# A change to a kernel

A Trainium2 kernel in raw Bass. Each change is traced through the code before it is run; then its result is given, and at the end why.

## The inputs

From the reference program:

~~~python
kernel_name = 'mk_conv_attn_hybrid_d2_conv_nchw384_r2_3d1904'
~~~

The reference program's inputs, by name, type and shape:

~~~text
x: float32 [16, 192, 32, 32]
L0_conv_ln_g: float32 [192, 32, 32]
L0_conv_ln_b: float32 [192, 32, 32]
L0_conv_wq_p: float32 [8, 24, 24]
L0_conv_bq_p: float32 [8, 24]
L0_conv_wq_d: float32 [192, 1, 3, 3]
L0_conv_bq_d: float32 [192]
L0_conv_wk_p: float32 [8, 24, 24]
L0_conv_bk_p: float32 [8, 24]
L0_conv_wk_d: float32 [192, 1, 3, 3]
L0_conv_bk_d: float32 [192]
L0_conv_wv_p: float32 [8, 24, 24]
L0_conv_bv_p: float32 [8, 24]
L0_conv_wv_d: float32 [192, 1, 3, 3]
L0_conv_bv_d: float32 [192]
L0_conv_alpha: float32 [8]
L0_conv_w_f: float32 [192, 192]
L0_conv_b_f: float32 [192]
L1_attn_W_qkv: float32 [576, 192]
L1_attn_W_proj: float32 [192, 192]
L1_attn_b_proj: float32 [192]
L1_ffn_gate_w: float32 [192, 4]
L1_ffn_gate_b: float32 [4]
L1_ffn_w1: float32 [4, 192, 768]
L1_ffn_b1: float32 [4, 768]
L1_ffn_w2: float32 [4, 768, 192]
L1_ffn_b2: float32 [4, 192]
~~~

## The kernel

This version passes the check below. Parts that the changes do not touch are left out, as marked.

~~~python
from contextlib import ExitStack
import concourse.bass as bass
from concourse import mybir
F32 = mybir.dt.float32
F32R = mybir.dt.float32r
BF16 = mybir.dt.bfloat16
I32 = mybir.dt.int32
U32 = mybir.dt.uint32
ALU = mybir.AluOpType
ACT = mybir.ActivationFunctionType
AX = mybir.AxisListType.X
NEG = -3.0e38
P = 128
BANK = 512
def hybrid_block_kernel(nc, x, ln_g, ln_b, conv_w, conv_bias_row, conv_taps, conv_bias, alpha_rows, w_f_t, b_f,
                        w_qkv_a, w_qkv_b, w_proj, w_proj_t, b_proj, gate_w_a, gate_w_b, gate_b, w1_a, w1_b, b1_t,
                        w2, b2, out):
    B, C, SH, SW = x.shape
    N = SH * SW
    NC = N // P
# ... lines 21 to 31 left out
    H, D = 6, C // 6
    PAIR_GROUPS = 3
    SCALE = float(D) ** -0.5
# ... lines 35 to 37 left out
    CB = C - P
    CE = C + E
    QC = N // BANK
    TPC = BANK // P
    PAIRS = NH // 2
    W = 32
    ROUNDS = [(kind, n) for f in range(2) for kind, n in (("pair", 2 * f), ("pair", 2 * f + 1), ("values", f))]
    NR = len(ROUNDS)
    assert (N, C, CB, QC, HC * NH) == (1024, 192, 64, 2, C) and KROWS[0] <= P
    NBLK = 2 * B * N // BANK + E - 1
    OPENED = 2 * N // BANK
# ... lines 49 to 51 left out
    BL = J + C
    EARLY = 5
    FRONT = EARLY + E
    FRONT_COL = NBLK + 1
# ... lines 56 to 64 stand in the diff
        place = [0]
        def at(name, shape, dt, offset):
            return nc.alloc_sbuf_tensor_at(name, shape, dt, offset=base + offset)
        def size(shape, dt):
# ... lines 69 to 72 left out
        def sb(name, shape, dt=F32):
            t = at(name, shape, dt, place[0])
            place[0] += size(shape, dt)
            return t
        def sb_split(name, shape):
            hi = sb(name + "_hi", shape, F32R)
            src = at(name + "_src", shape, F32, place[0])
# ... lines 80 to 85 left out
        x_sb = at("x_sb", [HALF, 2, N], F32, 2 * (PAIRS - 1) * RING)
        lng = at("lng", [HALF, 2, N], F32, 2 * PAIRS * RING)
        lnb = at("lnb", [HALF, 2, N], F32, 2 * PAIRS * RING + 4 * 2 * N)
        assert 2 * PAIRS * RING + 2 * 4 * 2 * N <= place[0]
        ident = sb("ident", [P, P])
        slot = sb("slot", [P, 2, B * NC], U32)
        share = sb("share", [P, 2, B * NC])
        U = place[0]
        wconv = [sb(f"wconv{s}", [P, NH, 3 * W]) for s in range(2)]
        wb_all = at("wb_all", [P, E, BL], F32, U)
        TAB = U + size([P, E, BL], F32)
        tab = at("tab", [1, TABLE], I32, TAB)
        assert TAB + size([1, TABLE], I32) <= place[0]
        wqa_hi, wqa_lo, wqa_src = sb_split("wqkv_a", [P, 3 * C])
        wqb_hi, wqb_lo, wqb_src = sb_split("wqkv_b", [P, 3 * C])
        wf_t = sb("wf_t", [2 * W, PAIRS, CE])
# ... lines 102 to 114 left out
        block_mask = sb("block_mask", [P, 2 * W])
        ones_avg = sb("ones_avg", [HALF, HALF])
        earlier = sb("earlier", [P, P])
        ones128 = sb("ones128", [P, P])
        before = sb("before", [P, E, E])
# ... lines 120 to 125 stand in the diff
        lm = sb("lm", [P, 2, 2 * W])
        mix = sb("mix", [P, 2, CE])
        sm = sb("sm", [P, 8])
# ... lines 129 to 131 left out
        tmv2 = sb("tmv2", [P, NC, 2])
        rstd2 = sb("rstd2", [P, 2, NC])
# ... lines 134 to 141 left out
        t_sb = sb("t_sb", [P, NC, CE])
        xn = at("xn", [HALF, 2, N], F32, place[0])
        v_sb = at("v_sb", [P, NC, C], F32, place[0])
        norm_sb = at("norm_sb", [P, 2 * P], F32, place[0] + 4 * NC * C)
        aT = at("aT", [P, 2 * P], F32, place[0] + 4 * NC * C + 4 * 2 * P)
        place[0] += 4 * 2 * N
        book_at = place[0]
# ... lines 149 to 159 left out
        is_open, at_place = book("is_open", [FRONT, E]), book("at_place", [FRONT, FRONT])
        front_key, front_rank = book("front_key", [FRONT]), book("front_rank", [FRONT])
        front = book("front", [2 * FRONT])
        assert booked[0] <= place[0]
        R_T = place[0]
        T0 = sb("T0_hi", [P, N], F32R)
        T1 = sb("T1", [P, N], F32R)
        T2 = sb("T2_lo", [P, N], F32R)
        NP = 3
        p_sb = [at(f"p_sb{n}", [P, N], F32, R_T + 4096 * n) for n in range(NP)]
        R = place[0]
        K = 1024
# ... lines 172 to 178 stand in the diff
            routed_at[0] += size([P] + shape, F32)
            return t
        gs, gx, gate, chosen, rank = (rt(name, [NC, E]) for name in "gs gx gate chosen rank".split())
        gcmp, geq = rt("gcmp", [NC, E, E]), rt("geq", [NC, E, E])
        ahead_of = at("ahead_of", [P, NC, E, NC], F32, routed_at[0] - 2 * 4 * NC * E * E)
        gsum, rowsum = rt("gsum", [NC, 4]), rt("rowsum", [E])
# ... lines 185 to 191 stand in the diff
        QKl = at("QKl", [P, 3, N], F32R, R + 60 * K)
        vp = at("vp", [P, 2, N], F32, R + 54 * K)
        PT = [at(f"PT{h}", [P, NC, P], F32, R + (48 + 4 * h) * K) for h in range(H)]
        A_END = R + 72 * K
        assert base + A_END <= nc.sbuf_usable_end, (base + A_END, nc.sbuf_usable_end)
        wp_src = [at(f"wp_src{i}", [P, C], F32, R + 65 * K + 768 * i) for i in range(4)]
        bp_src = at("bp_src", [P, 2], F32, R + 69 * K)
        bp_row = at("bp_row", [P, 2, P], F32, R + 70 * K)
        bpb = at("bpb", [P, C], F32, R + 71 * K)
        wtap = [at(f"wtap{s}", [P, NH, CM], F32, R + 54 * K + 3 * K * s) for s in range(2)]
        mask_wide = at("mask_wide", [P, P], F32, R + 68 * K)
# ... lines 203 to 220 stand in the diff
        g_lo = sb("g_lo", [P, 2, BANK], F32R)
        y_sb2 = [sb(f"y_rows{n}", [P, TPC, C]) for n in range(2)]
        got = [sb(f"got{n}", [P, TPC, 2, C]) for n in range(2)]
# ... lines 224 to 226 left out
        assert base + place[0] <= nc.sbuf_usable_end, (base + place[0], nc.sbuf_usable_end)
        cur_early = at("cur_early", [P, 4 * W1L], F32R, place[0] - 2 * 4 * (BANK + BANK))
        assert place[0] - 2 * 4 * (BANK + BANK) + 4 * 4 * W1L <= A_END
        ctx.enter_context(nc.sbuf_tensor("whole_map", [P, max(A_END, place[0]) // 4], F32))
        ps = ctx.enter_context(nc.psum_tensor("ps", [P, 8 * BANK], F32))
        def bank(b, n=1):
            return ps[:, b * BANK:(b + n) * BANK]
        def sem(name):
            return ctx.enter_context(nc.semaphore(name))
        def sems(text):
            return map(sem, text.split())
        conv_ps, qkT_ps, logit_ps, attnT_ps, mix_ps, y_ps = sems("conv_ps qkT_ps logit_ps attnT_ps mix_ps y_ps")
        lnT_ps, qk_ps, v_ps, s_ps, pT_ps, pv_ps, norm_ps, o_ps, stat_ps, count_ps = sems(
            "lnT_ps qk_ps v_ps s_ps pT_ps pv_ps norm_ps o_ps stat_ps count_ps")
        conv_sb, e_sb, mix_sb, T_hi, qk_hi, v_done, exp_sb, PT_act, norm_cp, gexp_sb = sems(
            "conv_sb e_sb mix_sb T_hi qk_hi v_done exp_sb PT_act norm_cp gexp_sb")
        chain, qkT_sb, qkT_sb2, lm_sb, attn_sb, attnT_sb, y_sb, veps, xhat_sb, T_lo, qk_lo, mx_sb, PT_dve, linv_sb, at_sb, o_sb = sems(
            "chain qkT_sb qkT_sb2 lm_sb attn_sb attnT_sb y_sb veps xhat_sb T_lo qk_lo mx_sb PT_dve linv_sb at_sb o_sb")
        xtwice_sb = sem("xtwice_sb")
        veps2, xhat2_sb, gsub, rowsum_sb, count_sb, slot_sb, table_sb = sems(
            "veps2 xhat2_sb gsub rowsum_sb count_sb slot_sb table_sb")
        xstat, img_veps, xg_sb, xn_sb, xn_flat, wide_sb, rstd_sb, rstd2_sb, tb_sb, img_rstd = sems(
            "xstat img_veps xg_sb xn_sb xn_flat wide_sb rstd_sb rstd2_sb tb_sb img_rstd")
        ring_ld = [sem(f"ring_ld{p}") for p in range(PAIRS)]
        WAVES = [(0, 2 * P), (2 * P, BANK), (BANK, N)]
        key_ld = [[sem(f"key_ld{w}_{j}") for j in range(2)] for w in range(3)]
        query_ld = [[sem(f"query_ld{w}_{j}") for j in range(2)] for w in range(3)]
        x_ld, t_st, sent, cleared, dram_written = sems("x_ld t_st sent cleared dram_written")
        scr_w = [sem(f"scr_w{h}") for h in range(2)]
        w_ld = {k: sem("w_ld_" + k) for k in "conv small proj qkv ln mask gate zero w1a w1b w2 bias".split()}
# ... lines 257 to 268 stand in the diff
        got_ld = [sem(f"got_ld{n}") for n in range(2)]
        tt_ld = [sem(f"tt_ld{n}") for n in range(2)]
        out_st = [sem(f"out_st{n}") for n in range(2)]
        block = ctx.enter_context(nc.Block())
        def rows_of(i):
            return xhat2_at[i + 1 == B]
# ... lines 275 to 282 left out
        def last_opened(i):
            return min(OPENED * (i + 1) + E - 1, NBLK) - 1
# ... lines 285 to 299 left out
        def clear_blocks(sp, i):
            for r in range(last_opened(i - 1) + 1 if i else 0, last_opened(i) + 1):
                sp.dma_start(routed[BANK * r:BANK * (r + 1), :], zero_rows[:, :]).then_inc(cleared, 16)
# ... lines 303 to 306 left out
        def load_queries(queue, w, j, r, part):
            cols, half = slice(*WAVES[w]), WAVES[w][0] // BANK
            inside_half = slice(WAVES[w][0] - BANK * half, WAVES[w][1] - BANK * half)
            queue.dma_start(QS[D * r:D * (r + 1), half, j:H:2, inside_half].bitcast(F32),
# ... lines 311 to 337 left out
        def newly_scored():
            ahead, with_unit, n = [0, 1, 2], [], 3
            for m in range(NU):
                mine = []
                while n < NU and n <= m + (2 if wide_unit(n) else 3):
                    mine.append(n)
                    n += 1
                with_unit.append(mine)
# ... lines 346 to 348 left out
        class Passage:
# ... lines 350 to 362 left out
            def done(self, n, eng):
# ... lines 364 to 386 left out
        UNITS = [(i, c) for i in range(B) for c in range(QC)]
        def finish_block(u):
            i, c = UNITS[u]
            return max(OPENED * (i + 1) + E - 1, FRONT) + 2 + c
# ... lines 391 to 394 left out
        UNIT_OF = {finish_block(u): u for u in range(len(UNITS))}
# ... lines 396 to 402 left out
        LATE = 7
        LATE_USES = []
# ... lines 405 to 413 left out
        def _(sp):
# ... lines 415 to 442 left out
            sp.dma_start(zero_rows.rearrange("(p k) c -> p (k c)", k=TPC), zeros[:, :]).then_inc(w_ld["zero"], 16)
            sp.wait_ge(w_ld["zero"], 16)
            clear_blocks(sp, 0)
            for i in range(B):
                if i:
                    sp.wait_ge(o_sb, NC * i)
                    sp.dma_start(tokens[i - 1], t_sb[:, :, 0:C]).then_inc(t_st, 16)
# ... lines 450 to 469 left out
                if i:
                    sp.wait_ge(sent, SENT * i)
# ... lines 472 to 489 left out
            def block_rows_of(what, r):
                if r >= FRONT:
                    return what[BANK * r:BANK * (r + 1), :]
                col = FRONT_COL + FRONT + r
                row = sp.value_load(tab[0:1, col:col + 1], min_val=0, max_val=BANK * (FRONT - 1))
                return what[bass.ds(row, BANK), :]
            def load_weights(r):
                expert = sp.value_load(tab[0:1, expert_col(r):expert_col(r) + 1], min_val=0, max_val=E - 1)
                if r >= 2:
                    sp.wait_ge(up_ps, J * (r - 1))
                sp.dma_start(weights_of(r)[:, :].bitcast(F32), w_all[:, bass.ds(expert, 1), 0:4 * W1L].rearrange("p e f -> p (e f)").bitcast(F32)
                             ).then_inc(cur_ld[r % 2], 16)
# ... lines 502 to 521 stand in the diff
                sp.wait_ge(outs_sb, 2 * u + 1)
                sp.dma_start(o_img[0:P, :], outs_a[u % 2][:, :]).then_inc(out_st[u % 2], 16)
                sp.wait_ge(outs_sb, 2 * u + 2)
                sp.dma_start(o_img[P:C, :], outs_b[u % 2][:, :]).then_inc(out_st[u % 2], 16)
            sp.wait_ge(front_sb, 1)
            sp.wait_ge(sent, SENT * (B - 1))
# ... lines 528 to 534 left out
                load_block(r)
            sp.wait_ge(o_sb, NC * B)
            sp.dma_start(tokens[B - 1], t_sb[:, :, 0:C]).then_inc(t_st, 16)
            for r in range(NBLK):
# ... lines 539 to 567 stand in the diff
            g.memset(wconv[0][:, :, :], 0.0)
            g.memset(wconv[1][:, :, :], 0.0)
            g.memset(wtap[0][:, :, :], 0.0)
            g.memset(wtap[1][:, :, :], 0.0)
# ... lines 572 to 582 left out
            g.memset(zeros[:, :], 0.0)
# ... lines 584 to 588 left out
            g.memset(ident[:, :], 0.0)
            g.memset(ident_bf[:, :], 0.0)
            g.memset(held[:, :], 0.0)
            g.memset(nblk[:, :, :], 0.0)
# ... lines 593 to 598 stand in the diff
                g.affine_select(out=m[:, :], in_=m[:, :], compare_op=ALU.not_equal, fill=1.0, base=0,
                                pattern=[[-1, P]], channel_multiplier=1)
            g.affine_select(out=keep_q[:, :], in_=keep_q[:, :], compare_op=ALU.is_ge, fill=NEG, base=0,
                            pattern=[[-1, P]], channel_multiplier=1)
            g.affine_select(out=earlier[:, :], in_=earlier[:, :], compare_op=ALU.is_ge, fill=0.0, base=-1,
                            pattern=[[1, P]], channel_multiplier=-1)
            g.affine_select(out=before[:, :, :], in_=before[:, :, :], compare_op=ALU.is_ge, fill=1.0, base=0,
                            pattern=[[-1, E], [1, E]], channel_multiplier=0)
            g.affine_select(out=before_k[:, :, :], in_=before_k[:, :, :], compare_op=ALU.is_ge, fill=1.0, base=0,
                            pattern=[[-1, NC], [1, NC]], channel_multiplier=0)
            bm = mask_wide[:, :].rearrange("p (h c) -> p h c", c=W)
            g.affine_select(out=bm, in_=bm, compare_op=ALU.is_ge, fill=NEG, base=0,
                            pattern=[[-W, P // W], [0, W]], channel_multiplier=1).then_inc(setup_pool, 1)
            pool.wait_ge(setup_pool, 6)
            g.affine_select(out=bm, in_=bm, compare_op=ALU.is_ge, fill=NEG, base=W - 1,
                            pattern=[[W, P // W], [0, W]], channel_multiplier=-1).then_inc(mask_rows, 1)
            pool.wait_ge(mask_rows, 1)
            g.affine_select(out=bm, in_=bm, compare_op=ALU.is_ge, fill=NEG, base=HC - 1,
                            pattern=[[0, P // W], [-1, W]], channel_multiplier=0).then_inc(setup_pool, 1)
            pool.wait_ge(setup_pool, 7)
            pool.wait_ge(img_rstd, 1)
            g.iota(order_r[TP, :], [[1, NBLK]], base=0, channel_multiplier=0, allow_small_or_imprecise_dtypes=True)
            g.memset(d_expert[TP, 1:E], 1.0)
            g.memset(d_expert[TP, 0:1], float(1 - E))
            g.memset(tab_f[TP, :], float(E - 1)).then_inc(setup_pool, 1)
# ... lines 624 to 628 left out
            def token_rstd2(i, j):
                pool.wait_ge(veps2, 2 * i + j + 1)
                ch = slice(TPC * j, TPC * (j + 1))
                g.tensor_tensor(rstd2[:, 1, ch], rstd2[:, 0, ch], minus_half[:, 0:TPC], ALU.pow).then_inc(rstd2_sb, 1)
# ... lines 633 to 640 left out
            def split_weights(hi, lo, src, last=False):
                g.tensor_copy(hi, src).then_inc(w_hi, 1)
                halves[0] += 1
                pool.wait_ge(w_hi, halves[0])
# ... lines 645 to 654 left out
            def split_behind(qc):
# ... lines 656 to 665 left out
                    split_first(1, 1)
                    split_second(1)
                if qc in (5, 6):
# ... lines 669 to 684 stand in the diff
                g.tensor_tensor(t_sb[:, ch, :], t_sb[:, ch, :],
                                b2p_bc[:, :].unsqueeze(1).to_broadcast([P, TPC, CE]), ALU.add).then_inc(tb_sb, 1)
# ... lines 687 to 699 stand in the diff
                    load_queries(g, 0, j, 2, QKh)
                pool.wait_ge(qk_lo, NQ * i + PAIR_GROUPS)
# ... lines 702 to 708 stand in the diff
                    if qc == 0:
                        output_bias(i, 1)
                    if qc == 2 and i + 1 < B:
# ... lines 712 to 718 left out
            def copy_biases(r):
                expert = pool.value_load(tab[0:1, expert_col(r):expert_col(r) + 1], min_val=0, max_val=E - 1)
                if r >= 2:
# ... lines 722 to 761 stand in the diff
            links = [0]
            def link(ins):
                links[0] += 1
                ins.then_inc(chain, 1)
                dve.wait_ge(chain, links[0])
# ... lines 767 to 774 left out
            def deviation(i, at_bank):
# ... lines 776 to 779 left out
                link(v.tensor_tensor(img[:, 2:3], img[:, 1:2], img[:, 1:2], ALU.mult))
# ... lines 781 to 784 left out
            def gain(i, h):
                if i == 0 and h == 0:
                    dve.wait_ge(w_ld["ln"], 32)
                v.scalar_tensor_tensor(out=x_sb[:, h, :], in0=x_sb[:, h, :], scalar=img[:, 0:1],
                                       in1=lng[:, h, :], op0=ALU.subtract, op1=ALU.mult).then_inc(xg_sb, 1)
            def shift(i, h):
# ... lines 791 to 797 left out
                rows = lambda a: a.rearrange("p (a b) -> p a b", b=SW)
                v.scalar_tensor_tensor(out=interior(h), in0=rows(x_sb[:, h, :]), scalar=img[:, 5:6],
                                       in1=rows(lnb[:, h, :]), op0=ALU.mult, op1=ALU.add).then_inc(xn_sb, 1)
# ... lines 801 to 812 left out
            v.tensor_tensor(block_mask[:, :], mask_wide[:, 0:2 * W], mask_wide[:, 2 * W:P], ALU.max)
            v.tensor_copy(ident_r[:, :], ident[:, :]).then_inc(setup_dve, 1)
            dve.wait_ge(w_ld["conv"], 16 * (2 * len(TAPS) + 4))
            for s in range(2):
                ins = v.tensor_tensor(wconv[s][:, :, 0:CM], wconv[s][:, :, 0:CM], wtap[s][:, :, :], ALU.mult)
            ins.then_inc(setup_dve, 1)
            dve.wait_ge(w_ld["proj"], 16 * 7)
            for k, rows in enumerate((P, CB)):
                v.tensor_copy(bp_row[0:rows, k, :], bp_src[0:rows, k:k + 1].to_broadcast([rows, P])
# ... lines 822 to 827 left out
            def split_qkv(hi, lo, src):
                dve.wait_ge(w_ld["qkv"], 32)
                queries = src[:, 0:2 * C].rearrange("p (f r) -> p f r", r=P)[:, :, 0:2 * D]
                link(v.tensor_scalar(queries, queries, SCALE, None, ALU.mult))
                link(v.tensor_copy(hi[:, :], src[:, :]))
                link(v.tensor_tensor(lo[:, :], src[:, :], hi[:, :].bitcast(F32), ALU.subtract))
            def gate_columns(of, rows):
                link(v.tensor_tensor(gtmp[0:rows, :, :], of[:, 0:C].unsqueeze(1).to_broadcast([rows, E, C]),
                                     gw_bc[0:rows, :, :].rearrange("p c e -> p e c"), ALU.mult))
                link(v.tensor_reduce(of[:, C:CE], gtmp[0:rows, :, :], AX, ALU.add))
            def finish_setup(step):
                if step == 0:
# ... lines 840 to 843 left out
                    gate_columns(wf_t[:, 0, :], 2 * W)
                if step == 1:
                    gate_columns(wf_t[:, 1, :], 2 * W)
                    gate_columns(wf_t[:, 2, :], 2 * W)
                if step == 2:
                    gate_columns(wf_t[:, 3, :], 2 * W)
# ... lines 850 to 868 left out
            def channel_attention(i, f):
                dve.wait_ge(e_sb, 2 * i + f + 1)
                link(v.reciprocal(sm[:, 4 + f:5 + f], sm[:, 2 + f:3 + f]))
                v.tensor_scalar(lm[:, f, :], lm[:, f, :], sm[:, 4 + f:5 + f], None, ALU.mult).then_inc(attn_sb, 1)
            def transposed_attention(i, f):
                dve.wait_ge(attnT_ps, 2 * i + f + 1)
                v.tensor_copy(attn_t[:, f, :], bank(6 + f)[0:2 * W, P:2 * P]).then_inc(attnT_sb, 1)
            def token_stats(i, k, done, count, mv, veps_of, signal):
                dve.wait_ge(done, NC * i + count)
                ins = v.bn_stats(tstat[:, k, :], t_sb[:, k, 0:C])
# ... lines 879 to 887 left out
            def normed(i, j):
                dve.wait_ge(rstd_sb, 2 * i + j + 1)
                for k in range(TPC * j, TPC * (j + 1)):
                    v.tensor_scalar(xhat[j][:, k % TPC, 0:C], t_sb[:, k, 0:C], tmv[:, k, 0:1], rstd[:, 1, k:k + 1],
                                    ALU.subtract, ALU.mult).then_inc(xhat_sb, 1)
# ... lines 893 to 907 left out
            def channel_mixed(i, k):
# ... lines 909 to 911 left out
                v.tensor_tensor(t_sb[:, k, :], bank(token_bank(k))[:, 0:CE], bf_bc[:, :], ALU.add).then_inc(y_sb, 1)
# ... lines 913 to 934 left out
            def weighted(i, qc):
# ... lines 936 to 939 left out
                if qc:
                    v.tensor_tensor(aT[:, :], acc_of(qc)[:, 0:2 * P], norm_sb[:, :], ALU.mult).then_inc(at_sb, 1)
                else:
                    v.tensor_tensor(aT[:, 0:P], acc_of(qc)[:, 0:P], norm_sb[:, 0:P], ALU.mult)
                    v.tensor_tensor(aT[0:2 * D, P:2 * P], acc_of(qc)[0:2 * D, P:2 * P], norm_sb[0:2 * D, P:2 * P],
                                    ALU.mult).then_inc(at_sb, 1)
            def attended(i, k):
# ... lines 947 to 949 left out
                v.tensor_tensor(t_sb[:, k, :], acc_of(k)[:, 0:CE], t_sb[:, k, :], ALU.add).then_inc(o_sb, 1)
            def second_stats(i, k):
                token_stats(i, k, o_sb, k + 1, tmv2, rstd2, veps2)
            def second_normed(i, j):
                dve.wait_ge(rstd2_sb, 2 * i + j + 1)
# ... lines 955 to 961 stand in the diff
                dve.wait_ge(rstd2_sb, 2 * (i + 1))
                link(v.tensor_tensor(gs[:, :, :], gtotal[:, :].unsqueeze(1).to_broadcast([P, NC, E]),
                                     bc(tmv2[:, :, 0]), ALU.mult))
                link(v.tensor_tensor(gs[:, :, :], t_sb[:, :, C:CE], gs[:, :, :], ALU.subtract))
                link(v.tensor_tensor(gs[:, :, :], gs[:, :, :], bc(rstd2[:, 1, :]), ALU.mult))
# ... lines 967 to 969 left out
            def routing(i):
# ... lines 971 to 973 left out
                for e in range(E):
                    o, m = other[:, :, e, :], mine[:, :, e, :]
                    v.tensor_tensor(gcmp[:, :, e, :], o, m, ALU.is_gt)
                    last_eq = v.tensor_tensor(geq[:, :, e, :], o, m, ALU.is_equal)
                link(last_eq)
                for e in range(E):
                    last_eq = v.tensor_tensor(geq[:, :, e, :], geq[:, :, e, :],
                                              before[:, e, :].unsqueeze(1).to_broadcast([P, NC, E]), ALU.mult)
# ... lines 982 to 987 left out
            def gate_weights(i):
                v.tensor_reduce(gsum[:, :, 2], gx[:, :, :], AX, ALU.add)
                link(v.tensor_tensor(gate[:, :, :], chosen[:, :, :], gx[:, :, :], ALU.mult))
                link(v.tensor_reduce(gsum[:, :, 1], gate[:, :, :], AX, ALU.add))
                link(v.scalar_tensor_tensor(out=gsum[:, :, 3], in0=gsum[:, :, 2], scalar=1e-9, in1=gsum[:, :, 1],
                                            op0=ALU.mult, op1=ALU.add))
                link(v.reciprocal(gsum[:, :, 1], gsum[:, :, 3]))
                link(v.tensor_tensor(gate[:, :, :], gate[:, :, :], bc(gsum[:, :, 1]), ALU.mult))
            def row_ranks(i):
                link(v.tensor_tensor(ahead_of[:, :, :, :],
                                     chosen[:, :, :].rearrange("p m e -> p e m").unsqueeze(1).to_broadcast([P, NC, E, NC]),
                                     before_k[:, :, :].unsqueeze(2).to_broadcast([P, NC, E, NC]), ALU.mult))
                link(v.tensor_reduce(rank[:, :, :], ahead_of[:, :, :, :], AX, ALU.add))
            bk = lambda a: a.unsqueeze(1).to_broadcast([P, NC, E])
            def open_blocks(i):
                old, new = nblk[:, i % 2, :], nblk[:, (i + 1) % 2, :]
                opening, first, in_old, in_new, edge, ahead = (seg[:, n, :] for n in range(6))
# ... lines 1005 to 1015 left out
                link(v.tensor_tensor(pairs, before[:, :, :], opening.unsqueeze(1).to_broadcast([P, E, E]), ALU.mult))
                link(v.tensor_reduce(first, pairs, AX, ALU.add))
                link(v.tensor_tensor(first, first, total_b[:, :].to_broadcast([P, E]), ALU.add))
                v.tensor_tensor(total_b[:, :], first[:, E - 1:E], opening[:, E - 1:E], ALU.add)
                v.tensor_tensor(in_new, first, old, ALU.subtract)
                v.tensor_scalar(edge, old, float(BANK), None, ALU.mult)
                link(v.tensor_tensor(in_old, last_blk[:, :], old, ALU.subtract))
                link(v.tensor_scalar(in_old, in_old, 1.0, float(BANK), ALU.add, ALU.mult))
                link(v.scalar_tensor_tensor(out=in_new, in0=in_new, scalar=float(BANK), in1=in_old,
                                            op0=ALU.mult, op1=ALU.subtract))
            def block_rows(i):
                opening, first, in_old, in_new, edge, ahead = (seg[:, n, :] for n in range(6))
                link(v.tensor_tensor(cand[:, 0, :, :], rank[:, :, :], bk(edge), ALU.is_ge))
                link(v.tensor_tensor(cand[:, 0, :, :], cand[:, 0, :, :], bk(in_new), ALU.mult))
# ... lines 1030 to 1032 left out
            def slots(i):
                cols = slice(NC * i, NC * (i + 1))
                v.scalar_tensor_tensor(out=cand[:, 0, :, :], in0=rank[:, :, :], scalar=BIG, in1=chosen[:, :, :],
                                       op0=ALU.subtract, op1=ALU.mult)
                link(v.tensor_tensor(cand[:, 1, :, :], rank[:, :, :], chosen[:, :, :], ALU.mult))
# ... lines 1038 to 1040 left out
                v.tensor_copy(slot[:, :, cols], pick[:, :, :]).then_inc(slot_sb, 1)
            def shares(i):
                cols = slice(NC * i, NC * (i + 1))
                link(v.tensor_tensor(cand[:, 0, :, :], rank[:, :, :], bc(pick[:, 0, :]), ALU.is_equal))
                link(v.tensor_tensor(cand[:, 0, :, :], cand[:, 0, :, :], gate[:, :, :], ALU.mult))
# ... lines 1046 to 1048 left out
            def block_table(i):
                opening, first, fresh, last = seg[:, 0, :], seg[:, 1, :], seg[:, 6, :], seg[:, 7, :]
# ... lines 1051 to 1062 left out
            def front_table():
# ... lines 1064 to 1078 left out
                v.tensor_copy(tab[:, FRONT_COL:TABLE], front[TP, :]).then_inc(front_sb, 1)
# ... lines 1080 to 1206 left out
                if n == 13:
                    shares(B - 1)
            def low_part(n):
# ... lines 1210 to 1215 stand in the diff
                    v.tensor_tensor(X2[r % 2][:, :], bank(LATE), X0[r % 2][:, :].bitcast(F32), ALU.subtract
                                    ).then_inc(xT_lo, 1)
                else:
                    v.tensor_tensor(X1[r % 2][64:P, :], bank(LATE)[64:P, :], X1[r % 2][64:P, :].bitcast(F32),
                                    ALU.subtract).then_inc(xT_lo, 1)
            def answer(r, pair):
                dve.wait_ge(acc_ps, 2 * r + pair + 1)
# ... lines 1223 to 1229 stand in the diff
                for tt in (2 * pair, 2 * pair + 1):
                    dve.wait_ge(y_acc, TPC * r + tt + 1)
                    ins = v.tensor_tensor(y_sb2[r % 2][:, tt, :], bank(acc_bank(r, tt))[:, C:2 * C],
                                          y_sb2[r % 2][:, tt, :], ALU.add)
                ins.then_inc(yrow_sb, 1)
            def combine(u, kk, a):
                i, c = UNITS[u]
# ... lines 1237 to 1243 stand in the diff
                                       scalar=share[:, a, col:col + 1], in1=tt_sb[u % 2][:, kk, :],
                                       op0=ALU.mult, op1=ALU.add).then_inc(comb, 1)
            TERMS = [(kk, a) for a in range(2) for kk in range(TPC)]
# ... lines 1247 to 1252 stand in the diff
                    answer(r - 1, 0)
                low_part(n)
                if j == 0 and r:
                    answer(r - 1, 1)
# ... lines 1257 to 1262 stand in the diff
                if j in (1, 2, 3) and r in UNIT_OF:
                    for kk, a in TERMS[2 * j:2 * j + 2]:
                        combine(UNIT_OF[r], kk, a)
            for pair in range(2):
                answer(NBLK - 1, pair)
            for u in range(len(UNITS)):
                if finish_block(u) >= NBLK:
                    for kk, a in TERMS:
                        combine(u, kk, a)
        @block.scalar
        def _(act):
            a = nc.scalar
            def conv_out(i, r):
                kind, n = ROUNDS[r]
                act.wait_ge(conv_ps, NR * i + r + 1)
                if kind == "pair" and n >= 2:
# ... lines 1279 to 1281 left out
                col = n if kind == "pair" else PAIRS + n
                dst = qk_pair[n % 2][:, :] if kind == "pair" else vp[:, n, :]
                a.activation(dst, bank(2 * (r % 2), 2), ACT.Identity, bias=convb[:, col:col + 1]).then_inc(conv_sb, 1)
# ... lines 1285 to 1341 left out
            for j in range(2):
                a.dma_start(convb[W * j:W * j + HC, 0:PAIRS], conv_bias[0:HC, j:NH:2],
                            allow_slow_non_contiguous=True).then_inc(w_ld["small"], 16)
                a.dma_start(convb[W * (2 + j):W * (2 + j) + HC, 0:PAIRS], conv_bias[W:W + HC, j:NH:2],
# ... lines 1346 to 1402 left out
            def high_x(r, half):
                act.wait_ge(xT_ps, 2 * r + half + 1)
                if r >= 2:
                    act.wait_ge(up_ps, J * (r - 1))
                a.activation((X0, X1)[half][r % 2][:, :], bank(LATE), ACT.Copy).then_inc(xT_hi, 1)
            def outputs(u, part):
# ... lines 1409 to 1411 left out
                dst, rows = ((outs_a, P), (outs_b, CB))[part]
                a.activation(dst[u % 2][:, :], bank(LATE)[0:rows, :], ACT.Copy).then_inc(outs_sb, 1)
# ... lines 1414 to 1440 left out
        def _(pe):
# ... lines 1442 to 1459 left out
            def conv(i, r):
                kind, n = ROUNDS[r]
# ... lines 1462 to 1504 left out
            def attention_transpose(i, f):
                pe.wait_ge(attn_sb, 2 * i + f + 1)
                t.transpose(bank(6 + f)[0:2 * W, P:2 * P], lm[:, f, :], ident[:, :]).then_inc(attnT_ps, 1)
# ... lines 1508 to 1600 left out
            def blocks_taken(i, n):
                pe.wait_ge(PT_act, N_ACT * i + passage(i).done(n, "act"))
                pe.wait_ge(PT_dve, N_DVE * i + passage(i).done(n, "dve"))
# ... lines 1604 to 1629 left out
            def output_projection(i, qc):
                pe.wait_ge(at_sb, NC * i + qc + 1)
                rows = P if qc else 2 * D
# ... lines 1633 to 1722 left out
            pe.wait_ge(front_sb, 1)
            def late_free(use):
# ... lines 1725 to 1727 left out
                kind, idx, part = LATE_USES[n - 1]
                if kind == "x":
                    pe.wait_ge(xT_lo, 2 * idx + part + 1)
                    pe.wait_ge(xT_hi, 2 * idx + part + 1)
                elif kind == "count":
                    pe.wait_ge(count_sb, B)
                else:
                    pe.wait_ge(outs_sb, 2 * idx + part + 1)
            def x_transposes(r, half):
                late_free(("x", r, half))
# ... lines 1738 to 1744 stand in the diff
                late_free(("out", u, part))
                pe.wait_ge(comb, 2 * TPC * (u + 1))
                c0, rows = ((0, P), (P, CB))[part]
                for kk in range(TPC):
                    last = t.transpose(bank(LATE)[0:rows, P * kk:P * (kk + 1)], tt_sb[u % 2][:, kk, c0:c0 + rows],
# ... lines 1750 to 1765 left out
            def down(n, pairs, expert):
                r, j = n // J, n % J
                w2j = w_all[:, bass.ds(expert, 1), 4 * W1L + 2 * C * j:4 * W1L + 2 * C * (j + 1)].rearrange(
                    "p e f -> p (e f)")
                pe.wait_ge(gelu_sb, n + 1)
                for pair in pairs:
                    for tt in (2 * pair, 2 * pair + 1):
                        if j == 0:
                            pos = TPC * r + tt - 5
                            if pos >= 0:
                                pe.wait_ge(yrow_sb, 2 * (pos // TPC) + pos % TPC // 2 + 1)
                        t.matmul(bank(acc_bank(r, tt))[:, 0:2 * C], g_hi[:, n % 2, P * tt:P * (tt + 1)], w2j,
# ... lines 1778 to 1780 left out
                    for tt in (2 * pair, 2 * pair + 1):
                        last = t.matmul(bank(acc_bank(r, tt))[:, 0:C], g_lo[:, n % 2, P * tt:P * (tt + 1)],
# ... lines 1783 to 1787 left out
            for half in range(2):
                x_transposes(0, half)
            up(0)
            for n in range(NT):
                r, j = n // J, n % J
                begins = r > 0 and j == 0
                if r == FRONT and j == 0:
# ... lines 1795 to 1801 left out
                if j in (4, 5) and r in UNIT_OF:
                    out_transposes(UNIT_OF[r], j - 4)
# ... lines 1804 to 1811 left out
            for u in range(len(UNITS)):
                if finish_block(u) >= NBLK:
                    for part in range(2):
                        out_transposes(u, part)
def kernel(**inputs):
# ... lines 1817 to 1823 left out
    def per_kind(parts):
        pad = np.zeros(parts[0].shape[:-1] + (32 - hc,), f)
        return np.ascontiguousarray(np.concatenate([parts[0], pad, parts[1], pad, parts[2]], axis=-1))
# ... lines 1827 to 1858 left out
~~~

## The check

Each version is built for the chip and then run in the instruction-level simulator with its race detector on. The run must end, and the outputs must be finite and agree with the reference within bounds. A version can fail by a data race, a semaphore race, a deadlock, NaN or inf, wrong values, a read of memory that it has not written, or a refusal by the build. The simulator fills memory that was never written with NaN and refuses most reads of bytes that still belong to an earlier tile.

## Change 1, to the kernel above

~~~diff
--- before.py
+++ after.py
@@ -56,9 +56,11 @@
     TABLE = FRONT_COL + 2 * FRONT
     scratch = nc.dram_tensor("padded_scratch", [C, XP], F32, kind="Internal").ap()
     inside_taps = nc.dram_tensor("inside_taps", [len(TAPS), SL], F32, kind="Internal").ap()
-    routed = nc.dram_tensor("routed_rows", [NBLK * BANK, C], F32, kind="Internal").ap()
-    answers = nc.dram_tensor("expert_rows", [NBLK * BANK, C], F32, kind="Internal").ap()
-    zero_rows = nc.dram_tensor("zero_rows", [BANK, C], F32, kind="Internal").ap()
+    RW = C + 1
+    PLACES = 2 * B * N
+    routed = nc.dram_tensor("routed_rows", [NBLK * BANK, RW], F32, kind="Internal").ap()
+    answers = nc.dram_tensor("expert_rows", [PLACES + 2 * BANK, C], F32, kind="Internal").ap()
+    zero_rows = nc.dram_tensor("zero_rows", [BANK, RW], F32, kind="Internal").ap()
     tokens = nc.dram_tensor("token_rows", [B, P, NC, C], F32, kind="Internal").ap()
     with ExitStack() as ctx:
         base = (nc.sbuf_base + 31) // 32 * 32
@@ -120,6 +122,7 @@
         before_k = sb("before_k", [P, NC, NC])
         opens = sb("opens", [P, NBLK // 2])
         minus_half = sb("minus_half", [P, 8])
+        unused_place = sb("unused_place", [P, 2, TPC])
         pstat = sb("pstat", [HALF, 4, 6])
         pmv = sb("pmv", [HALF, 2])
         img = sb("img", [HALF, 8])
@@ -172,7 +175,7 @@
         QS = at("QS", [P, 2, H, BANK], F32R, R)
         qkt = at("qkt", [P, NC, PAIRS, P], F32, R)
         xhat = [at(f"xhat{j}", [P, TPC, 2 * P], F32, R + (68, 12)[j] * K) for j in range(2)]
-        xhat2_at = [at("xhat2_0", [P, NC, C], F32, R + 16 * K)]
+        xhat2_at = [at("xhat2_0", [P, NC, RW], F32, R + 16 * K)]
         routed_at = [R + 48 * K]
         def rt(name, shape):
             t = at(name, [P] + shape, F32, routed_at[0])
@@ -185,7 +188,7 @@
         cand, pick = rt("cand", [2, NC, E]), rt("pick", [2, NC])
         opened, seg = rt("opened", [E, NBLK // 2]), rt("seg", [8, E])
         assert routed_at[0] <= R + 52 * K
-        attn_t = at("attn_t", [2 * W, 2, P], F32, R + 22 * K)
+        attn_t = at("attn_t", [2 * W, 2, P], F32, R + 23 * K)
         KS = at("KS", [P, H, N], F32R, R + 24 * K)
         qk_pair = [at(f"qk_pair{s}", [P, N], F32, R_T + 4 * K * s) for s in range(2)]
         QKh = at("QKh", [P, 3, N], F32R, R + 48 * K)
@@ -203,18 +206,20 @@
         inside = at("inside", [1, XP], F32, R + 60 * K)
         gw_bc = at("gate_w_bc", [P, C, E], F32, R + 51 * K)
         gtmp = at("gate_products", [P, E, C], F32, R_T + 8 * K)
-        zeros = at("zeros", [P, TPC * C], F32, R + 48 * K)
+        zeros = at("zeros", [P, TPC * RW], F32, R + 40 * K)
         place[0] = TAB + size([1, TABLE], I32)
         bcur = [sb(f"bcur{n}", [P, BL]) for n in range(2)]
         cur = [sb(f"cur{n}", [P, 4 * W1L], F32R) for n in range(2)]
         assert place[0] <= book_end
         place[0] = book_end
-        xgt = [sb(f"xgt{n}", [P, TPC, 2 * P]) for n in range(3)]
+        xgt = [sb(f"xgt{n}", [P, TPC, 1 + 2 * P]) for n in range(3)]
+        answer_place = [sb(f"answer_place{n}", [P, TPC], U32) for n in range(4)]
+        filler = sb("filler", [P, TPC])
         X0 = [sb(f"X0_hi{n}", [P, BANK], F32R) for n in range(2)]
         X1 = [sb(f"X1_{n}", [P, BANK], F32R) for n in range(2)]
         X2 = [sb(f"X2_lo{n}", [P, BANK], F32R) for n in range(2)]
-        xhat2_at.append(at("xhat2_1", [P, NC, C], F32, place[0]))
-        assert place[0] + 4 * NC * C <= R + 12 * K
+        xhat2_at.append(at("xhat2_1", [P, NC, RW], F32, place[0]))
+        assert place[0] + 4 * NC * RW <= R + 12 * K
         place[0] = max(place[0], R + 22 * K)
         g32 = sb("g32", [P, 2, BANK])
         g_hi = sb("g_hi", [P, 2, BANK], F32R)
@@ -257,12 +262,13 @@
         setup_pool, inside_zero, mask_rows, setup_dve, setup_pe, w_split = sems(
             "setup_pool inside_zero mask_rows setup_dve setup_pe w_split")
         RING_LOADS = 16 * len(TAPS)
+        ANSWERED = 16 * TPC
         STACK_LOADS = 16 * 3
         SENT = 16 * 2 * NC
         bcur_sb, xT_ps, xT_hi, xT_lo, up_ps, gelu_sb, lo_sb, down_ps, acc_ps, y_acc, yrow_sb = sems(
             "bcur_sb xT_ps xT_hi xT_lo up_ps gelu_sb lo_sb down_ps acc_ps y_acc yrow_sb")
         outT_ps, outs_sb, comb = sems("outT_ps outs_sb comb")
-        w_hi, front_sb = sem("w_hi"), sem("front_sb")
+        w_hi, front_sb, ids_sb, place_sb = sems("w_hi front_sb ids_sb place_sb")
         xgt_ld = [sem(f"xgt_ld{n}") for n in range(3)]
         cur_ld = [sem(f"cur_ld{n}") for n in range(2)]
         yrow_st = [sem(f"yrow_st{n}") for n in range(2)]
@@ -502,20 +508,25 @@
             def load_block(r):
                 if r >= 3:
                     sp.wait_ge(xT_ps, 2 * (r - 2))
+                    sp.wait_ge(place_sb, r - 2)
                 rows = block_rows_of(routed, r).rearrange("(p k) c -> p k c", k=TPC)
-                sp.dma_start(xgt[r % 3][:, :, 0:C], rows).then_inc(xgt_ld[r % 3], 16)
-                sp.dma_start(xgt[r % 3][:, :, C:2 * P], rows[:, :, P:C]).then_inc(xgt_ld[r % 3], 16)
-            def store_block(r):
-                sp.wait_ge(yrow_sb, 2 * (r + 1))
-                if r >= 2:
-                    sp.wait_ge(yrow_st[r % 2], 16 * (r // 2))
-                sp.dma_start(block_rows_of(answers, r).rearrange("(p k) c -> p k c", k=TPC),
-                             y_sb2[r % 2][:, :, :]).then_inc(yrow_st[r % 2], 16)
+                sp.dma_start(xgt[r % 3][:, :, 0:RW], rows).then_inc(xgt_ld[r % 3], 16)
+                sp.dma_start(xgt[r % 3][:, :, RW:1 + 2 * P], rows[:, :, 1 + P:RW]).then_inc(xgt_ld[r % 3], 16)
             def load_tokens(u):
                 i, c = UNITS[u]
                 if u >= 2:
                     sp.wait_ge(outT_ps, 2 * (u - 1))
                 sp.dma_start(tt_sb[u % 2][:, :, :], tokens[i, :, TPC * c:TPC * (c + 1), :]).then_inc(tt_ld[u % 2], 16)
+            def load_answers(u):
+                i, c = UNITS[u]
+                stored = max(last_opened(i), FRONT - 1)
+                for n in range(2):
+                    sp.wait_ge(yrow_st[n], ANSWERED * ((stored + 2 - n) // 2))
+                if u >= 2:
+                    sp.wait_ge(comb, 2 * TPC * (u - 1))
+                first = 2 * (N * i + BANK * c)
+                sp.dma_start(got[u % 2][:, :, :, :], answers[first:first + 2 * BANK, :].rearrange(
+                    "(k p a) c -> p k a c", p=P, a=2)).then_inc(got_ld[u % 2], 16)
             def store_output(u):
                 i, c = UNITS[u]
                 o_img = out[i].rearrange("c a b -> c (a b)")[:, BANK * c:BANK * (c + 1)]
@@ -539,29 +550,30 @@
                 if r + 1 == EARLY:
                     sp.wait_ge(t_st, 16 * B)
                     sp.wait_ge(table_sb, 1)
-                if r + 2 == EARLY:
-                    sp.wait_ge(sent, SENT * B)
                 if r + 1 < NBLK:
                     load_weights(r + 1)
                 if r + 1 in UNIT_OF:
                     load_tokens(UNIT_OF[r + 1])
-                if r:
-                    store_block(r - 1)
+                    load_answers(UNIT_OF[r + 1])
                 if r - 1 in UNIT_OF:
                     store_output(UNIT_OF[r - 1])
+                if r + 2 == EARLY:
+                    sp.wait_ge(sent, SENT * B)
                 if 1 <= r and r + 2 < NBLK:
                     load_block(r + 2)
-            store_block(NBLK - 1)
             for u in range(len(UNITS)):
                 if finish_block(u) >= NBLK:
                     load_tokens(u)
+            for u in range(len(UNITS)):
+                if finish_block(u) >= NBLK:
+                    load_answers(u)
             for u in range(len(UNITS)):
                 if finish_block(u) >= NBLK - 1:
                     store_output(u)
             for n in range(2):
                 sp.wait_ge(out_st[n], 32 * len(UNITS) // 2)
             for n in range(2):
-                sp.wait_ge(yrow_st[n], 16 * ((NBLK + 1 - n) // 2))
+                sp.wait_ge(yrow_st[n], ANSWERED * ((NBLK + 1 - n) // 2))
         @block.gpsimd
         def _(pool):
             g = nc.gpsimd
@@ -593,6 +605,8 @@
             g.memset(last_blk[:, :], 0.0)
             g.memset(total_b[:, :], 0.0)
             g.iota(opens[:, :], [[BANK, NBLK // 2]], base=0, channel_multiplier=0, allow_small_or_imprecise_dtypes=True)
+            g.iota(unused_place[:, :, :], [[BANK, 2], [1, TPC]], base=0, channel_multiplier=TPC,
+                   allow_small_or_imprecise_dtypes=True)
             g.memset(keep_q[:, :], 0.0).then_inc(setup_pool, 1)
             pool.wait_ge(setup_pool, 5)
             for m in (ident, ident_bf):
@@ -669,16 +683,24 @@
                     split_first(qc - 3, 0)
                     split_first(qc - 3, 1)
                     split_second(qc - 3)
-            def send(i, first, end):
-                pool.wait_ge(xhat2_sb, NC * i + end)
-                if first == 0:
+            def answer_ids(i, a, first, end):
+                pool.wait_ge(sent, SENT * i + 16 * end * a)
+                g.iota(rows_of(i)[:, first:end, 0:1], [[2 * P, end - first], [1, 1]],
+                       base=2 * (N * i + P * first) + a - PLACES, channel_multiplier=2,
+                       allow_small_or_imprecise_dtypes=True).then_inc(ids_sb, 1)
+            def send(i, a, first, end):
+                if (a, first) == (0, 0):
+                    pool.wait_ge(xhat2_sb, NC * (i + 1))
                     pool.wait_ge(slot_sb, i + 1)
                     pool.wait_ge(cleared, 16 * (last_opened(i) + 1))
+                    answer_ids(i, 0, 0, NC)
+                if a and first in (0, NC - 2):
+                    answer_ids(i, 1, first, NC - 2 if first == 0 else NC)
+                pool.wait_ge(ids_sb, 3 * i + (1 + (first >= NC - 2) if a else 0) + 1)
                 for k in range(first, end):
-                    for a in range(2):
-                        col = NC * i + k
-                        g.indirect_dma_start(routed[:, :], bass.IndirectOffsetOnAxis(ap=slot[:, a, col:col + 1], axis=0),
-                                             rows_of(i)[:, k, :], None).then_inc(sent, 16)
+                    col = NC * i + k
+                    g.indirect_dma_start(routed[:, :], bass.IndirectOffsetOnAxis(ap=slot[:, a, col:col + 1], axis=0),
+                                         rows_of(i)[:, k, :], None).then_inc(sent, 16)
             def output_bias(i, j):
                 ch = slice(TPC * j, TPC * (j + 1))
                 pool.wait_ge(xhat_sb, NC * i + TPC * (j + 1))
@@ -687,13 +709,14 @@
             for i in range(B):
                 unpad_image(pool, i)
                 if i:
-                    send(i - 1, 0, 3)
+                    send(i - 1, 0, 0, 6)
                 token_rstd(i, 0)
                 if i:
-                    send(i - 1, 3, 5)
+                    send(i - 1, 1, 0, 2)
+                    send(i - 1, 0, 6, NC)
                 token_rstd(i, 1)
                 if i:
-                    send(i - 1, 5, 6)
+                    send(i - 1, 1, 2, 4)
                 pool.wait_ge(qk_hi, NQ * i + PAIR_GROUPS)
                 for j in range(2):
                     load_queries(g, 0, j, 0, QKh)
@@ -702,7 +725,8 @@
                 for j in range(2):
                     load_queries(g, 0, j, 1, QKl)
                 if i:
-                    send(i - 1, 6, NC)
+                    send(i - 1, 1, 4, 6)
+                    send(i - 1, 1, 6, NC)
                 output_bias(i, 0)
                 for qc in range(NC):
                     inverse_wide(i, qc)
@@ -722,40 +746,33 @@
                     pool.wait_ge(yrow_sb, 2 * (r - 1))
                 g.tensor_copy(bcur[r % 2][:, :], wb_all[:, bass.ds(expert, 1), :].rearrange("p e f -> p (e f)")
                               ).then_inc(bcur_sb, 1)
-            def fetch(u):
-                i, c = UNITS[u]
-                last = last_opened(i)
-                done = max(last, FRONT - 1)
-                for n in range(2):
-                    pool.wait_ge(yrow_st[n], 16 * ((done + 2 - n) // 2))
-                if u >= 2:
-                    pool.wait_ge(comb, 2 * TPC * (u - 1))
-                for kk in range(TPC):
-                    for a in range(2):
-                        col = NC * i + TPC * c + kk
-                        g.indirect_dma_start(got[u % 2][:, kk, a, :], None, answers[0:BANK * (last + 1), :],
-                                             bass.IndirectOffsetOnAxis(ap=slot[:, a, col:col + 1], axis=0)
-                                             ).then_inc(got_ld[u % 2], 16)
+            def return_answers(r):
+                pool.wait_ge(place_sb, r + 1)
+                for tt in range(TPC):
+                    if tt % 2 == 0:
+                        pool.wait_ge(yrow_sb, 2 * r + tt // 2 + 1)
+                    g.indirect_dma_start(answers[:, :],
+                                         bass.IndirectOffsetOnAxis(ap=answer_place[r % 4][:, tt:tt + 1], axis=0),
+                                         y_sb2[r % 2][:, tt, :], None).then_inc(yrow_st[r % 2], 16)
             pool.wait_ge(w_ld["bias"], 32)
             pool.wait_ge(front_sb, 1)
             for r in range(2):
                 copy_biases(r)
             token_rstd2(B - 1, 1)
-            for r in range(2, EARLY - 1):
-                copy_biases(r)
-            send(B - 1, 0, 4)
-            copy_biases(EARLY - 1)
-            send(B - 1, 4, NC)
+            copy_biases(2)
+            return_answers(0)
+            send(B - 1, 0, 0, NC)
+            copy_biases(3)
+            return_answers(1)
+            send(B - 1, 1, 0, 6)
+            send(B - 1, 1, 6, NC)
             pool.wait_ge(t_st, 16 * B)
             pool.wait_ge(table_sb, 1)
-            for r in range(EARLY - 1, NBLK):
+            for r in range(3, NBLK):
                 if r + 1 < NBLK:
                     copy_biases(r + 1)
-                if r + 2 in UNIT_OF:
-                    fetch(UNIT_OF[r + 2])
-            for u in range(len(UNITS)):
-                if finish_block(u) >= NBLK + 2:
-                    fetch(u)
+                return_answers(r - 1)
+            return_answers(NBLK - 1)
         @block.vector
         def _(dve):
             v = nc.vector
@@ -955,7 +972,7 @@
                 if i and j == 0:
                     dve.wait_ge(sent, SENT * i)
                 for k in range(TPC * j, TPC * (j + 1)):
-                    v.tensor_scalar(rows_of(i)[:, k, :], t_sb[:, k, 0:C], tmv2[:, k, 0:1], rstd2[:, 1, k:k + 1],
+                    v.tensor_scalar(rows_of(i)[:, k, 1:RW], t_sb[:, k, 0:C], tmv2[:, k, 0:1], rstd2[:, 1, k:k + 1],
                                     ALU.subtract, ALU.mult).then_inc(xhat2_sb, 1)
             bc = lambda a: a.unsqueeze(2).to_broadcast([P, NC, E])
             def gating(i):
@@ -1210,6 +1227,13 @@
                 dve.wait_ge(gelu_sb, n + 1)
                 v.tensor_tensor(g_lo[:, n % 2, :], g32[:, n % 2, :], g_hi[:, n % 2, :].bitcast(F32),
                                 ALU.subtract).then_inc(lo_sb, 1)
+            def answer_places(r):
+                dve.wait_ge(xgt_ld[r % 3], 32 * (r // 3 + 1))
+                ids = xgt[r % 3][:, :, 0]
+                link(v.scalar_tensor_tensor(out=filler[:, :], in0=ids, scalar=0.0, in1=unused_place[:, r % 2, :],
+                                            op0=ALU.is_equal, op1=ALU.mult))
+                v.scalar_tensor_tensor(out=answer_place[r % 4][:, :], in0=ids, scalar=float(PLACES), in1=filler[:, :],
+                                       op0=ALU.add, op1=ALU.add).then_inc(place_sb, 1)
             def low_x(r, half):
                 dve.wait_ge(xT_hi, 2 * r + half + 1)
                 if half == 0:
@@ -1223,7 +1247,7 @@
                 if pair == 0:
                     dve.wait_ge(bcur_sb, r + 1)
                     if r >= 2:
-                        dve.wait_ge(yrow_st[r % 2], 16 * (r // 2))
+                        dve.wait_ge(yrow_st[r % 2], ANSWERED * (r // 2))
                 for tt in (2 * pair, 2 * pair + 1):
                     v.tensor_tensor(y_sb2[r % 2][:, tt, :], bank(acc_bank(r, tt))[:, 0:C], bcur[r % 2][:, J:BL],
                                     ALU.add).then_inc(y_acc, 1)
@@ -1237,7 +1261,7 @@
                 col = NC * i + TPC * c + kk
                 if (kk, a) == (0, 0):
                     dve.wait_ge(tt_ld[u % 2], 16 * (u // 2 + 1))
-                    dve.wait_ge(got_ld[u % 2], 16 * 2 * TPC * (u // 2 + 1))
+                    dve.wait_ge(got_ld[u % 2], 16 * (u // 2 + 1))
                 if a:
                     dve.wait_ge(comb, 2 * TPC * u + kk + 1)
                 v.scalar_tensor_tensor(out=tt_sb[u % 2][:, kk, :], in0=got[u % 2][:, kk, a, :],
@@ -1247,6 +1271,7 @@
             low_x(0, 0)
             gating(B - 1)
             low_x(0, 1)
+            answer_places(0)
             for n in range(NT):
                 r, j = n // J, n % J
                 if j == 0 and r:
@@ -1257,6 +1282,8 @@
                 late_route(n)
                 if j in (2, 4) and r + 1 < NBLK:
                     low_x(r + 1, j // 4)
+                if j == 4 and r + 1 < NBLK:
+                    answer_places(r + 1)
                 if j == J - 1 and r + 1 in UNIT_OF:
                     for kk, a in TERMS[0:2]:
                         combine(UNIT_OF[r + 1], kk, a)
@@ -1738,7 +1765,7 @@
                 if half == 0:
                     pe.wait_ge(xgt_ld[r % 3], 32 * (r // 3 + 1))
                 for tt in range(TPC):
-                    last = t.transpose(bank(LATE)[:, P * tt:P * (tt + 1)], xgt[r % 3][:, tt, P * half:P * (half + 1)],
+                    last = t.transpose(bank(LATE)[:, P * tt:P * (tt + 1)], xgt[r % 3][:, tt, 1 + P * half:1 + P * (half + 1)],
                                        ident[:, :])
                 last.then_inc(xT_ps, 1)
             def out_transposes(u, part):
~~~

### Trace

1. The hunks in the diff's order:
   - `RW = C + 1` = 193 widens `routed` and `zero_rows`. `answers` becomes `[PLACES + 2*BANK, C]`.
   - `unused_place` [P,2,4] is added. `xhat2_0` widens and `attn_t` moves from R+22K to R+23K. `zeros` moves to R+40K.
   - `xgt` becomes 257 columns wide. `answer_place` (4 slots) and `filler` are added, and `xhat2_1` widens.
   - `ANSWERED` = 64, with new semaphores `ids_sb` and `place_sb`.
   - SP: `load_block` changes, `store_block` goes, `load_answers` arrives, and the `sent` wait moves.
   - Pool: an iota, `answer_ids`, `send` split by `a`, and `return_answers` in place of `fetch`.
   - DVE: xhat2 is written to columns 1:RW, `answer_places` is added, and the waits in `answer` and `combine` change.
   - PE: the transposes read from column 1.

2. Ids and places. The iota gives 2*(1024i + 128k + p) + a - PLACES, which runs from -PLACES to -1 and is never 0. Cleared rows hold 0. `filler` is therefore 0 for a real row and 512*(r%2) + 4p + tt for an empty one. Adding PLACES gives 0..PLACES-1 for real rows and at most PLACES+1023 for empty ones, and `answers` has PLACES+1024 rows. `load_answers` reads `(k p a)` from 2*(N*i+BANK*c), the same order. The values are exact in fp32. Bounds and mapping close.

3. `xgt`. The first DMA fills 0:193. The second fills 193:257, 64 columns, from 129:193, also 64. PE half 1 reads 129:257, all written. Reuse for r=3 waits `xT_ps` >= 2 and `place_sb` >= 1, the two readers of block 0. Closed.

4. Space. `xhat2_0` takes 8*193*4 = 6176 bytes, from R+16384 to R+22560. `attn_t` begins at R+23552 and ends at R+24576, where `KS` starts. `xhat2_1` is held by its assert. `zeros` takes 3088 bytes at R+40K, inside `KS`. SP waits `w_ld["zero"]` after reading it. The first writes of `KS` are in omitted lines, so that overlap cannot be settled here.

5. `answer_place` and the answer stores. Does `return_answers(r)` mix increments on `yrow_st[r%2]`? It adds 4*16 = 64. Block r+2 cannot raise `yrow_sb` until DVE has passed `yrow_st[r%2]` >= 64*((r+2)//2), which includes all of block r. So for r=2 the wait is 64, met only by block 0's four DMAs. `load_answers` waits at the same multiples of 64. The empty-row places of r and r+2 are equal, but the same wait orders them, and r and r+1 differ by 512. Closed. `filler` is linked before its read.

6. Is there a deadlock at the tail? Pool's `return_answers(0)` needs block 0's answers, then the a=0 sends follow. `return_answers(1)` needs block 1, loaded before the `sent` wait at r=3. DVE's `answer(2)` needs return 0 and `answer(3)` needs return 1. `answer(4)` needs return 2, which comes after the sends and `table_sb`. The routing work sits in `late_route`, partly omitted; `shares(B-1)` is printed at n = 13. SP also needs `table_sb` before it loads the weights of block 5. No cycle appears in the printed lines.

7. Now `sent` in the image loop, for image i-1 = 0. `SENT` = 16*16 = 256. The order on Pool is:
   - `send(0,0,0,6)`: a=0 for k 0..5, six DMAs, total 96.
   - `send(0,1,0,2)`: first `answer_ids(0,1,0,6)` with `sent` >= 16*6*1 = 96. Exactly six are issued, so 96 means all six are complete. The iota over k 0..5 is safe. Then two more DMAs, total 128.
   - `send(0,0,6,8)`: two more, total 160.
   - `send(0,1,2,4)`: total 192.
   - `send(0,1,4,6)`: total 224.
   - `send(0,1,6,8)`: `answer_ids(0,1,6,8)` waits `sent` >= 16*8*1 = 128.

8. Can 128 be met without the a=0 DMAs of k=6 and 7? Fourteen DMAs are issued, up to 224. The required readers are the ninth and tenth issued. Even with completions in issue order, 128 is reached by k 0..5 of a=0 and k 0..1 of a=1. The other eight may then be in flight. The Trainium skill's page "DMA: Bandwidth & Descriptors" says a DMA's sixteen increments come from engines that finish independently, and that a shared semaphore lets a later DMA's increments fill the count of an earlier one. So, by the count alone, different sets of increments could meet this wait.

9. Does another wait order them? Between the two sends Pool waits on `veps`-type counts, `qk_hi`, `qk_lo` and `ids_sb`; the printed ones do not report `sent`. `ids_sb` counts the iotas, not the DMAs. The next instruction is the iota writing `rows_of(0)[:, 6:8, 0:1]`, bytes that the a=0 DMAs of k=6 and 7 read. If it runs early, a row goes out with the a=1 id. Taken alone, the count is therefore both ambiguous and too low.

10. The last image. `send(B-1,0,0,NC)` issues eight, then `answer_ids(B-1,1,0,6)` waits for six times 16 beyond `SENT*(B-1)`. By the count alone, those 96 could come from k=6, 7 and partial shares of others while some k in 0..5 still reads its id. The same page says two DMAs on one engine or queue are not ordered in completion. By the count alone, this wait is open to different increments. The following wait for 128 has fourteen issued, so by the count alone it is open too.

11. `load_answers` beside later `return_answers`: both address `answers`, but the places are distinct, as blocks loaded early beside `send` were distinct rows of `routed`. The answers that are read have been waited for.

12. Weighing. The places, `xgt` reuse and `yrow_st` counts hold. The counts on `sent` inside `answer_ids` are in doubt: partial waits of 128 with 224 issued, and 96 with 128 issued. The wait itself may be met by unordered increments before the iota touches the ids, so a semaphore race is forecast first. A data race on the id column is its consequence and the nearest alternative.

Verdict before the run: it fails with a semaphore race (chance of passing: 13 in 100).

### Result

The version failed with a data race.

~~~text
RaceCondition: Single-core race (core 0)
WRITE(cur1_188) without proper synchronization with prior op READ(unused_place_97) which is DVE instruction #4370, but this WRITE is only synchronized with DVE instructions through #4367. The current op is SDMA packets on HWDGE queue of SP (qSPDynamicHW) engines 0,1,2,3,4,5,6,7,8,9,10,11,12,13,14,15 (#1241 on engine 0).
Prior Instruction I-16817 : DVE TensorScalarPtr wait:S[xgt_ld1]>=64 out=[dt.float32@filler_196_set:[[4, 128], [1, 4]]] in=[dt.float32@xgt1_190_set:[[1028, 128], [257, 4]], 0, dt.float32@unused_place_97_set:[[8, 128], [1, 4]]] op0=AluOpType.is_equal reverse0=False op1=AluOpType.mult reverse1=False apply_transpose=False is_tensor_scalar_addr=False is_scalar_tensor_tensor=True is_tensor_tensor_scan=False negate_second_output=False  update:S[chain]++1
Current Instruction I-1851 :  SP DMACopy out=[dt.float32@cur1_188_set:[[3072, 128], [1, 3072]]] in=[dt.float32@w_all_49_set:R[SP_tmp_1849][[21504, 128], [1, 3072]]] queue=qSPDynamicHW mode=Copy oob_is_err=True cce_op=AluOpType.bypass single_packet=False ant_dge_precooked=False  update:S[cur_ld1]+=16
~~~

## Trying a fix

The write is SP's `load_weights(5)` filling `cur1`. The prior read is DVE #4370, the filler step of `answer_places(4)`: `xgt_ld1` >= 64 means r % 3 = 1 and r // 3 = 1. SP is synchronized only through DVE #4367. The change allocates `unused_place` with `sb` after `U`, beside setup constants. Later `place[0]` restarts at `TAB + size([1, TABLE], I32)`, and `bcur` and `cur` are laid over that range, so `cur1` covers `unused_place`. The other constants there die earlier, but this one is read for every block. An added wait would only let weights replace the offsets needed from block 5 on. It needs bytes that live to the end: beside `slot` and `share`, below `U`. `filler` and `answer_place` already lie past `book_end`.

~~~diff
--- before.py
+++ after.py
@@ -93,4 +93,5 @@
         slot = sb("slot", [P, 2, B * NC], U32)
         share = sb("share", [P, 2, B * NC])
+        unused_place = sb("unused_place", [P, 2, TPC])
         U = place[0]
         wconv = [sb(f"wconv{s}", [P, NH, 3 * W]) for s in range(2)]
@@ -123,5 +124,4 @@
         opens = sb("opens", [P, NBLK // 2])
         minus_half = sb("minus_half", [P, 8])
-        unused_place = sb("unused_place", [P, 2, TPC])
         pstat = sb("pstat", [HALF, 4, 6])
         pmv = sb("pmv", [HALF, 2])
~~~

The 32 bytes per partition now lie below `U`, outside `wb_all`, `tab`, `bcur` and `cur`, and every total up to `book_end` stays equal. The late tiles start 32 bytes higher, so `place[0] <= book_end` loses 32 bytes; `t_sb` and `xn` alone add over 14000 there, so slack is likely. The partial `sent` waits remain the main risk: the run got past them, but a later check may still name them. Chance of passing: 77 in 100.

The patched version passed the check.

The pass confirms that moving `unused_place` below `U` ends the overlap; the patched version was not run on a chip. It cures the fault and gives up no overlap or part of the change, only 32 bytes of the room below `book_end`. "every total up to `book_end` stays equal" was too wide: `U`, `TAB` and the offsets from there to the old place of `unused_place` rise by 32 bytes, and those after it are unchanged. Naming `load_weights(5)` rests on the left-out `weights_of`, and "The other constants there die earlier" on left-out uses. The pass shows that the checker accepts the partial `sent` waits in `answer_ids`.

## Why change 1 failed

A rewound allocator hands out the same bytes again, so whatever was placed between `U` and `book_end` must have its last read before the first write of the tile laid over it. The rule comes from `place[0] = TAB + size([1, TABLE], I32)`. Before the change there was no `answer_places` to read this range in the block loop, and `slot` and `share`, which outlive setup, stood below `U`.

On a chip the same bytes are overwritten, by whichever load first fills `cur[1]`. Real rows still get filler 0 from finite weights. Empty rows get `PLACES` plus a weight. Whether a small negative weight converts to a real place below `PLACES` is not settled here, and the harm was not run.

The trace in hindsight. No step placed `unused_place` in the SBUF map. Step 2 computed "`filler` is therefore 0 for a real row and 512*(r%2) + 4p + tt" and assumed that the iota's values survive to the last block. Step 4 checked `xhat2`, `attn_t` and `zeros` but skipped this buffer, although the printed `U = place[0]` and `assert place[0] <= book_end` mark the range that is used twice. Step 5, and step 11 with "the places are distinct", also leaned on the intact table, and step 12's claim that the places "hold" repeats the error for empty rows.

Steps 7 to 10 judged the waits by the counts alone, by which `sent` >= 128 could be met by eight other DMAs while the a=0 sends of k=6 and 7 are unfinished. One number in step 8 is false: with fourteen DMAs issued and eight complete, six may be in flight, not "The other eight". The checker raised nothing there, and the patched version keeps those waits. By the DMA page's account of shared semaphores the hazard may remain on a chip, not run. Step 12 ranked it first, and the run named another fault.

To carry over. When a constant is added to an SBUF map whose allocator is rewound, check whether it lies in the reused range and compare its last read with the first write of every buffer laid over it.
